# A change to a kernel

A Trainium2 kernel in raw Bass. Each change is traced through the code before it is run; then its result is given, and at the end why.

## The inputs

From the reference program:

~~~python
kernel_name = 'mk_gnn_resnorm_d1_gnn_r32_ce6c53'
~~~

The reference program's inputs, by name, type and shape:

~~~text
x: float32 [3125, 128]
src: int32 [53125]
dst: int32 [53125]
edge_attr_64: float32 [53125, 64]
L0_gnn_u: float32 [1, 4]
L0_gnn_W1: float32 [192, 128]
L0_gnn_b1: float32 [128]
L0_gnn_g1: float32 [128]
L0_gnn_be1: float32 [128]
L0_gnn_W2: float32 [256, 256]
L0_gnn_b2: float32 [256]
L0_gnn_g2: float32 [256]
L0_gnn_be2: float32 [256]
L0_gnn_Wl: float32 [256, 128]
L0_gnn_bl: float32 [128]
~~~

## The kernel

This version passes the check below. Parts that the changes do not touch are left out, as marked.

~~~python
from contextlib import ExitStack
import concourse.bass as bass
from concourse import mybir
F32 = mybir.dt.float32
BF16 = mybir.dt.bfloat16
I32 = mybir.dt.int32
ALU = mybir.AluOpType
ACT = mybir.ActivationFunctionType
AX_X = mybir.AxisListType.X
P = 128
EPS = 1e-5
TINY = 1e-20
TILES = 4
GROUP = TILES * P
U = 4
KEEP = 3
WIN = 64
BEYOND = 64
WIDE = 256
EARLY = 3
QUAD = 32
ROWS0 = 2
ROWS1 = 20
PAIRS1 = 16
NODEQ = 2
def node_tiles(i):
    return 2 if ROWS0 <= i < PAIRS1 else 1 if ROWS0 <= i < ROWS1 else 0
def gnn_kernel(nc, E, x, xt, src, src_rows, dst, dst_rows, ea, W1, b1, g1, be1, W2, b2, g2, be2, Wl, bl, out):
    N, F = x.shape
    NI, FE = ea.shape[0], ea.shape[1] // 2
    H2 = W2.shape[1] // P
    NT = 25
    PN = N // NT
    NG = NI * U
    assert F == P and FE * 2 == P and NT * PN == N and H2 == 2
    assert (NG - 1) * GROUP < E <= NG * GROUP
    YROWS = 25 * P
    NB = (N + WIDE) // WIDE
    NAGG = NB * WIDE
    assert NAGG >= N + WIN and NI % 2 == 0
    CH = 4 * PN
    CHUNKS = [(c, min(CH, N - c)) for c in range(0, N, CH)]
    NC = len(CHUNKS)
    DVE_MEAN = 2
    DVE_RELU = 4
    DVE_NORM = [0, 0, 0, 0, 2, 2, 1]
    BATCH = [(t, min(4, NT - t)) for t in range(0, NT, 4)]
    XLOADS = [BATCH[0:1], BATCH[1:2], BATCH[2:4], BATCH[4:]]
    YSAVES = [BATCH[0:2], BATCH[2:4], BATCH[4:6], BATCH[6:]]
    ytab = nc.dram_tensor("ytab", (YROWS, F), F32, kind="Internal").ap()
    h2x_dram = nc.dram_tensor("h2x_dram", (P, H2, N), F32, kind="Internal").ap()
    spill = nc.dram_tensor("spill", (NI, P, TILES * F), F32, kind="Internal").ap()
    rc_dram = nc.dram_tensor("rc_dram", (N,), F32, kind="Internal").ap()
    hot_dram = nc.dram_tensor("hot_dram", (NI, P, U * TILES * WIN), BF16, kind="Internal").ap()
    ctx = ExitStack()
    with ctx:
        def sb(name, shape, dt=F32):
            return ctx.enter_context(nc.sbuf_tensor(name, shape, dt))
        def pb(name, shape):
            return ctx.enter_context(nc.psum_tensor(name, shape, F32))
        def sem(name):
            return ctx.enter_context(nc.semaphore(name))
        GF = TILES * F
        res = sb("res", [P, NI * KEEP * GF])
        work = sb("work", [P, 6, GF])
        away = [work[:, 0, :], work[:, 1, :]]
        folded = [work[:, 3, 2 * F:3 * F], work[:, 3, 3 * F:4 * F]]
        gdiag = work[:, 3, 3 * F:4 * F]
        mx = work[:, 0:4, :]
        onesf = work[:, 3, F:2 * F]
        back = work[:, 4, :]
        work2 = sb("work2", [P, 4, TILES * WIN])
        eat = [work2[:, :, :].rearrange("p q e -> p (q e)"), work[:, 4:6, :].rearrange("p a f -> p (a f)")]
# ... lines 74 to 77 left out
        hotb2 = work[:, 5, :].bitcast(BF16).rearrange("p (q w) -> p q w", q=U)
        agg = sb("agg", [P, NAGG])
        cnt = sb("cnt", [P, NAGG])
        srci = sb("srci", [P, TILES, NG], I32)
# ... lines 82 to 96 left out
        RCN = NI // 2 - 5
        XTP = NT // RCN
        RCP = 5
        RCW = N // RCP
        CUTS = [(0, PN // 16 * 16), (PN // 16 * 16, PN)]
        NODEIN = 16 * ((H2 + len(CUTS)) * (RCN + 1) + 3 + 3 * H2)
        TAB = 16 * (len(CUTS) * len(YSAVES) + 1)
# ... lines 104 to 106 left out
        giota = hotb[:, :, :].rearrange("p q w -> p (q w)").bitcast(F32)
        at = NI * KEEP * GF
        def tail(n):
            nonlocal at
            at -= n
            return res[:, at:at + n]
        ysb = tail(NT * F)
        NODES = range(ROWS0, ROWS1)
        NODEAT = [P * sum(node_tiles(m) for m in range(i)) for i in range(ROWS1 + 1)]
        srcz = tail(NODEAT[-1] // 2).bitcast(BF16)
        TAB0 = at
        xt0 = tail(N)
        XT0 = at
        dsti = tail(TILES * NG)
        drow = tail(GROUP)
# ... lines 122 to 129 left out
        near = 0
        def head(n):
            nonlocal near
            near += n
            return res[:, near - n:near]
        h2 = head(H2 * N)
        xn = head(NT * F)
        w2 = head(H2 * P)
        wl = head(H2 * F)
        blr = head(F)
        zo = head(NT * F)
        h2r = head(H2 * N)
        z = head(NT * F)
        bs2 = head(NC * 6)
        sm2 = head(2 * NC)
        junk = head(4 * CH)
        bs3 = head(NT * 6)
        mv3 = head(NT * 2)
        rs3 = head(NT)
        nm3 = head(NT)
        colh = head(16)
        mv2 = head(2 * H2)
        assert H2 * N + NT * F + (H2 + H2 + 1) * P <= 9 * KEEP * GF and near <= (NI - 3) * KEEP * GF
        XP = 20
        XW = XP * NT
        XSTEPS = [(h, k, min(XP, PN - k)) for k in range(0, PN, XP) for h in range(H2)]
        w2x = agg[:, 0:H2 * P]
        h2x = agg[:, 3 * GF:3 * GF + XW]
        xgt = [agg[:, (1 + k) * GF:(2 + k) * GF] for k in range(2)]
        sq = [agg[:, (4 + k) * GF:(5 + k) * GF] for k in range(2)]
        assert XW <= 512 and len(XSTEPS) <= XT0 // (KEEP * GF) - 1
        psT = [pb(f"psT{i}", [P, 512]) for i in range(2)]
        psH = [pb(f"psH{i}", [P, GF]) for i in range(2)]
        psC = [pb(f"psC{i}", [P, GF]) for i in range(2)]
        psS = pb("psS", [P, 512])
        psX = pb("psX", [P, 512])
        psA = [psH[0], psH[1], psC[0], psC[1]]
        psP = [psH[0], psH[1], psT[0], psC[1]]
        gram = psT[0][:, F:2 * F]
        iotap = psC[0][:, U * WIN:(U + 1) * WIN]
        nodep = psC[0][0:PN, (U + 1) * WIN:(U + 1) * WIN + NT]
        NODECUT = [(t, t + 5) for t in range(0, NT, 5)]
        NB5 = len(NODECUT)
        NODEROWS = 12
        srcn = res[:, NODEROWS * KEEP * GF:NODEROWS * KEEP * GF + NODEAT[-1]]
        LONE = TAB0 - NT * P
        lone_hot = res[:, LONE:TAB0]
        pair_hot = res[:, LONE - 2 * NT * P:LONE]
        assert LONE - 2 * NT * P >= PAIRS1 * KEEP * GF and LONE >= ROWS1 * KEEP * GF
        assert NODEROWS * KEEP * GF + NODEAT[-1] <= PAIRS1 * KEEP * GF
        def node_chunk(i, b):
            t0, t1 = NODECUT[b]
            w = node_tiles(i) * P
            return (pair_hot if i < PAIRS1 else lone_hot)[0:PN, t0 * w:t1 * w]
        PRODUCTS = [(0, q) for q in range(U)] + [(1, 0)]
        for i in range(1, NI):
            order = [(i, 1), (i, 2), (i, 3)] + ([(i + 1, 0)] if i + 1 < NI else [])
            PRODUCTS += order if i not in NODES else order[1:] + order[:1]
        def products_through(i, q):
            return PRODUCTS.index((i, q)) + 1
        negu = psX[:, 0:F].unsqueeze(1).broadcast_to([P, TILES, F])
        COLS = [(k, min(512, NAGG - k)) for k in range(0, NAGG, 512)]
        psK = [psT[1], psC[0], psH[0]]
        assert NG <= P and WIN * U <= 512
        BANK = [psT[0], psT[1], psS] + psA
        s_x = [sem(f"x_loaded{k}") for k in range(len(XLOADS))]
        s_w1x = sem("w1x_loaded")
        s_w = sem("w_loaded")
        s_rows = sem("dst_loaded")
        s_src = sem("src_loaded")
        s_node = sem("node_numbers_ready")
        s_srcb = sem("src_rows_spread")
        s_srcz = sem("src_rows_less_partition")
        consts_kept = sem("constants_in_psum")
        nhot_ready = sem("node_onehots_ready")
        nhot_used = sem("node_onehots_used")
        rows_kept = sem("node_rows_turned_copied")
        rows_added = sem("node_rows_added")
        s_cols = sem("cols_loaded")
        s_ident = sem("ident_ready")
        s_pool = sem("pool_chain")
        s_wsgn = sem("w1_signed")
        s_dv = sem("dve_chain")
        s_rowf = sem("rows_as_float")
        s_rowt = sem("rows_turned")
        s_idx = sem("indices_ready")
        s_wide = sem("widest_window_ready")
        s_yps = sem("y_psum")
        s_ysb = sem("y_ready")
        s_zr = sem("zeros_ready")
        s_tab = sem("table_written")
        x_ps = sem("w2_x_psum")
        x_out = sem("w2_x_copied")
        x_saved = sem("w2_x_saved")
        ea_loaded = [sem(f"ea_loaded{i}") for i in range(2)]
        prod_ready = sem("ea_product_ready")
        gathered = [[sem(f"gathered{p}_{i}") for i in range(U)] for p in range(2)]
        x_gathered = [sem(f"x_rows_gathered{i}") for i in range(EARLY)]
        xg_turned = sem("x_rows_turned")
# ... lines 229 to 295 left out
        def c(i, n=1):
            return col[:, i:i + n]
        def resg(i, q):
            return res[:, bass.ds((i * KEEP + q) * GF, GF)]
        def slot(i, par, q):
            return resg(i, q) if q < KEEP else away[par]
        def tiles(g):
            return g.rearrange("p (j f) -> p j f", j=TILES)
        def first(i, q, back_by):
            return isinstance(i, int) and U * i + q < back_by
        def normalise(act, b, zv, zov):
            t0, n = BATCH[b]
            act.wait_ge(s_ln, b + 1)
            for t in range(t0, t0 + n - DVE_NORM[b]):
                act.activation(zov[:, t, :], zv[:, t, :], ACT.Identity, bias=nm3[0:PN, t:t + 1],
                               scale=rs3[0:PN, t:t + 1]).then_inc(s_zo, 1)
        def counts_out(q):
            q.dma_start(cntc[0:PN, :], cnt[0:1, 0:N]).then_inc(s_cc, 16)
        def counts_to_dram(q):
            q.wait_ge(s_rc, 2)
            q.dma_start(rc_dram.rearrange("(p t) -> p t", t=NT), cntc[0:PN, :]).then_inc(s_rcd, 16)
        def counts_back(q, k):
            if k == 0:
                q.wait_ge(s_rcd, 16)
                q.wait_ge(agg_set, 2)
            cut = slice(k * RCW, (k + 1) * RCW)
            q.dma_start(cnt[:, cut], rc_dram[cut].partition_broadcast(P)).then_inc(s_rcb, 16)
        def invert_counts(dve):
            dve.wait_ge(s_cc, 16)
            dve.tensor_scalar(cntc[0:PN, :], cntc[0:PN, :], 1.0, None, ALU.max).then_inc(s_rc, 1)
            dve.wait_ge(s_rc, 1)
            dve.reciprocal(cntc[0:PN, :], cntc[0:PN, :]).then_inc(s_rc, 1)
        def general(dve, resg):
            iota0, now = giota[:, 0:WIDE], giota[:, WIDE:2 * WIDE]
            dve.tensor_copy(work[0:1, 2, 0:NG], basei[0:1, :]).then_inc(g_base, 1)
            dve.wait_ge(agg_set, 2)
            dve.memset(agg[:, :], 0.0)
            dve.memset(cnt[:, :], 0.0)
            dve.wait_ge(hot_back[0], 16)
# ... lines 335 to 339 left out
            with dve.Fori(0, NI) as i:
                for q in range(U):
                    g = U * i + q
                    if q == KEEP:
                        dve.wait_ge(g_back, 16 * (i + 1))
                    dve.tensor_tensor(tiles(mx[:, 0, :]), tiles(resg(i, q) if q < KEEP else back), negu, ALU.max
                                      ).then_inc(g_m, 1)
                    dve.wait_ge(g_iota, (NB + 1) * g + 1)
                    dve.tensor_copy(now, iota0).then_inc(g_iota, 1)
                    with dve.Fori(0, NB) as b:
# ... lines 350 to 356 left out
                        dve.wait_ge(g_summed, NB * g + b + 1)
                        a = agg[:, bass.ds(b * WIDE, WIDE)]
                        n = cnt[:, bass.ds(b * WIDE, WIDE)]
                        dve.tensor_tensor(a, a, psH[0][:, 0:WIDE], ALU.add)
                        dve.tensor_tensor(n, n, psH[1][:, 0:WIDE], ALU.add).then_inc(g_added, 1)
                        dve.wait_ge(g_added, NB * g + b + 1)
            none = res[:, NI * KEEP * GF - NAGG:NI * KEEP * GF]
            dve.tensor_scalar(none, cnt[:, :], 0.0, None, ALU.is_equal).then_inc(g_added, 1)
            dve.wait_ge(g_added, NB * NG + 1)
            dve.sem_inc(s_masked, 1)
            dve.tensor_scalar(none, none, c(C_U), -1.0, ALU.mult, ALU.mult).then_inc(g_added, 1)
            dve.wait_ge(g_added, NB * NG + 2)
            dve.tensor_tensor(agg[:, :], agg[:, :], none, ALU.add)
            invert_counts(dve)
            dve.drain().then_inc(sums_over, 1)
        block = ctx.enter_context(nc.Block())
        @block.sync
        def _(sp):
# ... lines 375 to 388 left out
            def load_ea(i, par):
                if not first(i, 0, 2 * U):
                    sp.wait_ge(prod_ready, max(products_through(i - 2, q) for q in range(U)))
                sp.dma_start(eat[par], ea[bass.ds(i, 1), :, :].rearrange("i p e -> (i p) e")).then_inc(ea_loaded[par], 16)
            def spill_out(i, par):
                sp.wait_ge(h_ready, U * i + U)
                sp.dma_start(spill[bass.ds(i, 1), :, :].rearrange("a p f -> (a p) f"), away[par]).then_inc(spilled[par], 16)
# ... lines 396 to 405 left out
            for k, v in enumerate((g2, be2, b2)):
                for h in range(H2):
                    sp.dma_start(k2[:, 2 * k + h:2 * k + h + 1],
                                 v[h * P:(h + 1) * P].rearrange("(p a) -> p a", a=1)).then_inc(s_nodein, 16)
# ... lines 410 to 419 left out
            def load_hot(i, par):
                sp.dma_start((hotb, hotb2)[par][:, :, :].rearrange("p q w -> p (q w)"),
                             hot_dram[bass.ds(i, 1), :, :].rearrange("a p w -> (a p) w")
                             ).then_inc(hot_back[par], 16)
            def load_back(i):
                sp.wait_ge(m_ready, U * i + 1)
                sp.sem_inc(slot_passed, 1)
                sp.wait_ge(reload, 16 * (i + 1))
                sp.sem_inc(slot_passed, 1)
                sp.dma_start(resg(i, 0), spill[bass.ds(i + 1, 1), :, :].rearrange("a p f -> (a p) f")
                             ).then_inc(reload, 16)
            h2v = h2.rearrange("p (h t c) -> p h t c", h=H2, t=NT)
            xnv2 = xn[0:PN, :].rearrange("p (t f) -> p t f", t=NT)
            def load_nodes(k, half):
                for h in range(H2 if half == 0 else 0):
                    sp.dma_start(h2v[:, h, bass.ds(k * XTP, XTP), :],
                                 h2x_dram[:, h, bass.ds(k * XTP * PN, XTP * PN)].rearrange("p (t c) -> p t c", c=PN)
                                 ).then_inc(s_nodein, 16)
                if half == 1:
                    for a, b in CUTS:
                        sp.dma_start(xnv2[a:b, bass.ds(k * XTP, XTP), :],
                                     x[bass.ds(k * XTP * PN, XTP * PN), :].rearrange("(t p) f -> p t f", p=PN)[a:b]
                                     ).then_inc(s_nodein, 16)
            def load_rest():
                for h in range(H2):
                    sp.dma_start(h2v[:, h, RCN * XTP:NT, :],
                                 h2x_dram[:, h, RCN * XTP * PN:N].rearrange("p (t c) -> p t c", c=PN)
                                 ).then_inc(s_nodein, 16)
                for a, b in CUTS:
                    sp.dma_start(xnv2[a:b, RCN * XTP:NT, :],
                                 x[RCN * XTP * PN:N, :].rearrange("(t p) f -> p t f", p=PN)[a:b]).then_inc(s_nodein, 16)
            def load_weights():
                sp.dma_start(w2, W2[F:2 * F, :]).then_inc(s_nodein, 16)
                sp.dma_start(wl.rearrange("p (k c) -> p k c", k=H2), Wl.rearrange("(k p) c -> p k c", k=H2)
                             ).then_inc(s_nodein, 16)
                sp.dma_start(blr[0:PN, :], bl.partition_broadcast(PN)).then_inc(s_nodein, 16)
# ... lines 456 to 460 left out
            sp.wait_ge(prod_ready, NG)
            sp.dma_start(back, spill[0, :, :]).then_inc(reload, 16)
            load_hot(1, 1)
            spill_out(NI - 1, 1)
# ... lines 465 to 468 left out
                def load_step(i, par):
                    sp.wait_ge(hotf_ready, U * (i - 1))
                    sp.sem_inc(slot_passed, 1)
                    load_hot(i, par)
                    load_back(i - 1)
# ... lines 474 to 486 left out
            with sp.Else():
                sp.wait_ge(reload, 16)
                sp.dma_start(back, spill[0, :, :]).then_inc(g_back, 16)
                with sp.Fori(1, NI) as i:
                    sp.wait_ge(g_m, U * i)
                    sp.sem_inc(slot_passed, 1)
                    sp.dma_start(back, spill[bass.ds(i, 1), :, :].rearrange("a p f -> (a p) f")
                                 ).then_inc(g_back, 16)
                sp.wait_ge(g_m, NG)
# ... lines 496 to 502 left out
                        load_nodes(k, half)
                load_weights()
                load_rest()
            ov = out.rearrange("(t p) f -> p t f", p=PN)
            zov = zo[0:PN, :].rearrange("p (t f) -> p t f", t=NT)
            for b, (t, n) in enumerate(BATCH):
                by_dve = sum(DVE_NORM[:b + 1])
                sp.wait_ge(s_zo, t + n - by_dve)
                if by_dve:
                    sp.wait_ge(s_zod, by_dve)
                for c0, c1 in CUTS:
                    sp.dma_start(ov[c0:c1, t:t + n, :], zov[c0:c1, t:t + n, :]).then_inc(s_out, 16)
            sp.wait_ge(s_out, 16 * len(CUTS) * len(BATCH))
        @block.gpsimd
        def _(pool):
            pool.memset(ident[:, :], 0.0).then_inc(s_pool, 1)
            pool.wait_ge(s_pool, 1)
            pool.affine_select(out=ident[:, :], in_=ident[:, :], compare_op=ALU.not_equal, fill=1.0, base=0,
                               pattern=[[-1, P]], channel_multiplier=1).then_inc(s_ident, 1)
            pool.memset(zeros, 0.0).then_inc(s_zr, 1)
            pool.iota(iota[:, :], [[1, WIN]], base=0, channel_multiplier=0,
                      allow_small_or_imprecise_dtypes=True)
            pool.iota(nodeid, [[1, NT]], base=0, channel_multiplier=NT,
                      allow_small_or_imprecise_dtypes=True).then_inc(s_node, 1)
            pool.memset(onesb[:, :], 1.0)
            pool.memset(onesf, 1.0).then_inc(s_onesf, 1)
            pool.memset(ones[:, :], 1.0)
            pool.memset(epsc[:, :], EPS)
            pool.drain().then_inc(s_set, 1)
            def gather_x(q):
                rows = slot(0, 0, q)
                for j in range(TILES):
                    pool.indirect_dma_start(
                        rows[:, j * F:(j + 1) * F], None, x,
                        bass.IndirectOffsetOnAxis(ap=srci[:, j, q:q + 1], axis=0)
                    ).then_inc(x_gathered[q], 16)
            def gather(i, q):
                g = U * i + q
                if g >= U:
                    pool.wait_ge(h_ready, g - 3)
                if i >= 2 and q == KEEP:
                    pool.wait_ge(spilled[i % 2], 16 * (i // 2))
                if (i + 1) * KEEP * GF > XT0 and q == 0:
                    pool.wait_ge(x_ps, len(XSTEPS))
                if (i + 1) * KEEP * GF > TAB0 and q == 0:
                    pool.wait_ge(nhot_used, NB5 * len(NODES))
                rows = res[:, (i * KEEP + q) * GF:(i * KEEP + q + 1) * GF] if q < KEEP else away[i % 2]
                for j in range(node_tiles(i) if q == NODEQ else 0, TILES):
                    pool.indirect_dma_start(
                        rows[:, j * F:(j + 1) * F], None, ytab,
                        bass.IndirectOffsetOnAxis(ap=srci[:, j, g:g + 1], axis=0)
                    ).then_inc(gathered[i % 2][q], 16)
            pool.wait_ge(s_src, 16)
            for q in range(EARLY):
                if q == EARLY - 1:
                    pool.wait_ge(s_yps, len(BATCH))
                gather_x(q)
            pool.wait_ge(s_tab, TAB)
            pool.wait_ge(s_idx, 1)
            for i in range(NI):
                for q in range(EARLY if i == 0 else 0, U):
                    gather(i, q)
            def add_window(i, q):
                g = U * i + q
                base = nc.values_load(basei[0:1, bass.ds(g, 1)], engines=(mybir.EngineType.Pool,), min_val=0,
                                      max_val=N, skip_runtime_bounds_check_because="dst holds node numbers")
                pool.wait_ge(wsum_ready, g + 1)
                if not first(i, q, 1):
                    pool.wait_ge(agg_added, g)
                w = agg[:, bass.ds(base, WIN)]
                pool.tensor_tensor(w, w, wsum[:, q, :], ALU.add).then_inc(agg_added, 1)
            pool.wait_ge(s_wide, 1)
            wide = pool.value_load(rowi[0:1, 0:1], min_val=0, max_val=N)
            with pool.If(wide < WIN):
                pool.wait_ge(agg_set, 3)
                for i in range(2):
                    for q in range(U):
                        add_window(i, q)
                with pool.Fori(1, NI // 2) as k:
                    for i in (2 * k, 2 * k + 1):
                        for q in range(U):
                            add_window(i, q)
                pool.wait_ge(agg_added, NG)
                pool.sem_inc(sums_over, 1)
            pool.wait_ge(sums_over, 1)
            pool.wait_ge(s_rcb, 16 * RCP)
            for c0, cw in CHUNKS[DVE_MEAN:]:
                pool.tensor_tensor(agg[:, c0:c0 + cw], agg[:, c0:c0 + cw], cnt[:, c0:c0 + cw], ALU.mult
                                   ).then_inc(s_meanp, 1)
        @block.tensor
        def _(pe):
            pe.wait_ge(s_ident, 1)
            def spread_bases():
                pe.wait_ge(s_rowf, 2)
                pe.matmul(psT[0][:, 0:NG], drowb[0:NG, :], ident[0:NG, 0:NG], start=True, stop=True)
                pe.transpose(psT[1][0:1, 0:NG], rowst[0:NG, 2:3], ident[0:NG, 0:NG]).then_inc(s_rowt, 1)
            xtv = xt0.rearrange("f (t p) -> f t p", t=NT)
            LISTS = len(BATCH) - 1
# ... lines 601 to 615 left out
            def product(i, par, nth, q):
                g = U * i + q
                if q == 0:
                    pe.wait_ge(ea_loaded[par], 16 * nth)
                pe.wait_ge(h_ready, g - U + 1)
                more = q == NODEQ and i in NODES
                for b in range(2):
                    last = pe.matmul(psP[q][:, b * 2 * F:(b + 1) * 2 * F], ea_cols(par, q, b),
                                     w1e[:, :, :].rearrange("p a f -> p (a f)"), start=(b == 0 or not more),
                                     stop=not more)
                last.then_inc(prod_ready, 1)
            def node_rows(i):
                w = node_tiles(i) * P
                pe.wait_ge(h_ready, U * (i - 1) + 2)
                for b, (t0, t1) in enumerate(NODECUT):
                    pe.wait_ge(nhot_ready, NB5 * (i - ROWS0) + b + 1)
                    for t in range(t0, t1):
                        k = (t - t0) * w
                        last = pe.matmul(psP[1][:, 0:w], ysb[0:PN, t * F:(t + 1) * F], node_chunk(i, b)[:, k:k + w],
                                         start=(t == 0), stop=(t == NT - 1))
                    last.then_inc(nhot_used, 1)
            def rows_back(i):
                pe.wait_ge(rows_kept, i - ROWS0 + 1)
                for j in range(node_tiles(i)):
                    last = pe.matmul(psP[NODEQ][:, j * F:(j + 1) * F], rowst_sb[:, j * P:(j + 1) * P], ident[:, :],
                                     start=False, stop=(j == node_tiles(i) - 1))
                last.then_inc(rows_added, 1)
            def ea_cols(par, q, b):
                at = (q * 2 + b) * P
                return eat[par][:, at:at + P]
            def turn_first(q):
                if q < EARLY:
                    pe.wait_ge(x_gathered[q], 64)
                    if q >= 2:
                        pe.wait_ge(xg_copied, q - 1)
                    for j in range(TILES):
                        last = pe.transpose(psC[q % 2][:, j * P:(j + 1) * P], slot(0, 0, q)[:, j * F:(j + 1) * F],
                                            ident[:, :])
                    last.then_inc(xg_turned, 1)
            def product_first(q):
# ... lines 656 to 660 left out
                for b in range(2):
                    last = pe.matmul(psP[q][:, b * 2 * F:(b + 1) * 2 * F], ea_cols(0, q, b),
                                     w1e[:, :, :].rearrange("p a f -> p (a f)"), start=(b == 0), stop=(q >= EARLY and b == 1))
                if q < EARLY:
                    pe.wait_ge(xg_copied, q + 1)
# ... lines 666 to 669 left out
            def counts(i, par):
                pe.wait_ge(hotb_ready, i + 1)
                if i:
                    pe.wait_ge(cnt_placed, i)
                    pe.wait_ge(x_out, min(i, len(XSTEPS)))
                for j in range(TILES):
                    last = pe.matmul(psT[1][:, 0:U * WIN].rearrange("p (q w) -> p q w", q=U), onesb[:, :],
                                     hot[par][:, :, j * WIN:(j + 1) * WIN], start=(j == 0), stop=(j == TILES - 1))
                last.then_inc(cnt_ps, 1)
            def x_product(m):
                h, k, n = XSTEPS[m]
                pe.wait_ge(cnt_placed, m + 1)
                pe.matmul(psT[1][:, 0:n * NT].rearrange("o (p t) -> o p t", t=NT), w2x[:, h * P:(h + 1) * P],
                          xtv[:, :, k:k + n].rearrange("f t p -> f p t"), start=True, stop=True).then_inc(x_ps, 1)
            def edge_step(i, par, nth):
                if i in NODES:
                    node_rows(i)
                else:
                    product(i, par, nth, 1)
                if i <= len(XSTEPS):
# ... lines 690 to 694 left out
                counts(i, par)
                if i in NODES:
                    pe.wait_ge(rows_kept, i - ROWS0 + 1)
                    product(i, par, nth, 1)
                    rows_back(i)
# ... lines 700 to 717 left out
            def stay_awake(n):
                for _ in range(n):
                    pe.matmul(psH[1][:, 0:P], ident[:, :], ident[:, :], start=True, stop=True)
# ... lines 721 to 736 left out
            def window_sum(i, q):
                g = U * i + q
                pe.wait_ge(m_ready, g + 1)
                pe.wait_ge(hotf_ready, g + 1)
                if not first(i, q, 4):
                    pe.wait_ge(wsum_ready, g - 3)
                for j in range(TILES):
                    n = min(WIN + BEYOND, (TILES - j) * WIN)
                    last = pe.matmul(psA[q][:, 0:n], mx[:, q, j * F:(j + 1) * F], hotf[:, q, j * WIN:j * WIN + n],
                                     start=(j == 0), stop=(j == TILES - 1))
                last.then_inc(summed, 1)
# ... lines 748 to 769 left out
            pe.wait_ge(s_w2s, 1)
            for h in range(H2):
                last = pe.matmul(psX[:, 2 * F + h:2 * F + h + 1], w2[:, h * P:(h + 1) * P], c(C_U), start=True,
                                 stop=True)
            last.then_inc(s_w2s, 1)
            prods = [(n, h) for n in range(NC) for h in range(H2)]
            for k, (n, h) in enumerate(prods):
                c0, cw = CHUNKS[n]
                if n < DVE_MEAN:
                    pe.wait_ge(s_mean, n + 1)
                else:
                    pe.wait_ge(s_meanp, n + 1 - DVE_MEAN)
                if k >= len(BANK):
                    pe.wait_ge(s_h2, k - len(BANK) + 1)
                pe.matmul(BANK[k % len(BANK)][:, 0:cw], w2[:, h * P:(h + 1) * P], agg[:, c0:c0 + cw], start=True,
                          stop=True).then_inc(s_h2ps, 1)
            def bias(b):
                for t in range(BATCH[b][1]):
                    pe.matmul(BANK[b][0:PN, t * F:(t + 1) * F], ident[0:PN, 0:PN], blr[0:PN, :], start=(t == 0),
                              stop=False)
            pe.wait_ge(s_h2, len(prods))
            pe.wait_ge(s_nodein, NODEIN)
            for b in range(4):
                bias(b)
            assert len(BATCH) <= len(BANK)
            for b, (t0, n) in enumerate(BATCH):
                pe.wait_ge(s_h2r, b + 1 if b < DVE_RELU else H2 * (b + 1) - DVE_RELU)
                pe.wait_ge(s_h2rd, min(b + 1, DVE_RELU))
                for t in range(n):
                    o = BANK[b][0:PN, t * F:(t + 1) * F]
                    for h in range(H2):
                        n0 = h * N + (t0 + t) * PN
                        last = pe.matmul(o, h2r[:, n0:n0 + PN], wl[:, h * F:(h + 1) * F], start=False,
                                         stop=(t == n - 1 and h == H2 - 1))
                last.then_inc(s_ops, 1)
                if 1 <= b < len(BATCH) - 3:
                    bias(b + 3)
        @block.scalar
        def _(act):
# ... lines 809 to 816 left out
            def x_rows_out(q):
                act.wait_ge(xg_turned, q + 1)
                if q >= 2:
                    act.wait_ge(prod_ready, q - 1)
                act.activation(xgt[q % 2], psC[q % 2][:, :], ACT.Copy).then_inc(xg_copied, 1)
            def squares(i, q):
                g = U * i + q
                act.wait_ge(h_ready, g + 1)
                act.activation(sq[g % 2], slot(i, i % 2, q), ACT.Square).then_inc(sq_ready, 1)
            def hot_out(i, par):
                act.wait_ge(hotb_ready, i + 1)
                act.dma_start(hot_dram[bass.ds(i, 1), :, :].rearrange("a p w -> (a p) w"),
                              hot[par][:, :, :].rearrange("p q w -> p (q w)")).then_inc(hot_saved[par], 16)
            def x_product_out(m):
                h, k, n = XSTEPS[m]
                act.wait_ge(x_ps, m + 1)
                if m:
                    act.wait_ge(x_saved, 16 * m)
                act.activation(h2x[:, 0:n * NT], psT[1][:, 0:n * NT], ACT.Copy).then_inc(x_out, 1)
                act.wait_ge(x_out, m + 1)
                act.dma_start(h2x_dram[:, h, k * NT:(k + n) * NT], h2x[:, 0:n * NT]).then_inc(x_saved, 16)
            def place_counts(i):
                bases = [nc.values_load(basei[0:1, bass.ds(U * i + q, 1)], engines=(mybir.EngineType.Activation,),
                                        min_val=0, max_val=N,
                                        skip_runtime_bounds_check_because="dst holds node numbers") for q in range(U)]
                act.wait_ge(cnt_ps, i + 1)
                if i:
                    act.wait_ge(cnt_placed, i)
                for q in range(U):
                    r = QUAD * q
                    last = act.activation(cnt[r:r + 1, bass.ds(bases[q], WIN)],
                                          psT[1][r:r + 1, q * WIN:(q + 1) * WIN], ACT.Copy)
                last.then_inc(cnt_placed, 1)
            def whole_counts(n):
                c0, cw = COLS[n]
                act.wait_ge(cnt_summed, n + 1)
                act.activation(cnt[:, c0:c0 + cw], psK[n % len(psK)][:, 0:cw], ACT.Copy).then_inc(cnt_whole, 1)
# ... lines 854 to 866 left out
            def rows_out(i):
                w = node_tiles(i) * P
                act.wait_ge(nhot_used, NB5 * (i - ROWS0 + 1))
                act.activation(rowst_sb[:, 0:w], psP[1][:, 0:w], ACT.Copy).then_inc(rows_kept, 1)
            for i in range(1, NI - 1):
                if i in NODES:
                    rows_out(i)
                if i <= len(XSTEPS):
# ... lines 875 to 890 left out
            def mark_edgeless(half):
                if half == 0:
                    act.wait_ge(cnt_whole, len(COLS))
                    act.wait_ge(x_saved, 16 * len(XSTEPS))
                else:
                    act.wait_ge(sq_summed, 2)
                cut = slice(half * NAGG // 2, (half + 1) * NAGG // 2)
                act.activation(agg[:, cut], cnt[:, cut], ACT.Relu, bias=ones[:, :], scale=-1.0).then_inc(agg_set, 1)
            mark_edgeless(0)
            mark_edgeless(1)
# ... lines 901 to 905 left out
            def hot_rows(i, q, par, uses):
                g = U * i + q
                if q == 0:
                    act.wait_ge(hot_back[par], 16 * uses)
                if not first(i, q, 4):
                    act.wait_ge(summed, g - 3)
                act.activation(hotf[:, q, :], (hotb, hotb2)[par][:, q, :], ACT.Copy).then_inc(hotf_ready, 1)
            def window_out(i, q):
                g = U * i + q
                act.wait_ge(summed, g + 1)
                if not first(i, q, 4):
                    act.wait_ge(agg_added, g - 3)
                act.activation(wsum[:, q, :], psA[q][:, 0:WIN], ACT.Copy).then_inc(wsum_ready, 1)
            def spread_step(i, par, uses):
                for q in range(U):
                    hot_rows(i, q, par, uses)
                    if q >= 2:
                        window_out(i, q - 2)
                    elif not (isinstance(i, int) and i == 0):
                        window_out(i - 1, q + 2)
            act.wait_ge(prod_ready, NG)
# ... lines 927 to 934 left out
            for n, (c0, cw) in enumerate(CHUNKS):
                act.wait_ge(s_h2, H2 * (n + 1))
                hc = h2[:, N + c0:N + c0 + cw]
                if n >= 2:
# ... lines 939 to 949 left out
            def relu(n):
                c0, cw = CHUNKS[n]
                for h in range(H2 if n >= DVE_RELU else 1):
                    act.activation(h2r[:, h * N + c0:h * N + c0 + cw], h2[:, h * N + c0:h * N + c0 + cw], ACT.Relu,
                                   bias=colh[:, 12 + h:13 + h], scale=colh[:, 10 + h:11 + h]).then_inc(s_h2r, 1)
# ... lines 955 to 964 left out
        def _(dve):
            chain = [0]
            def link(ins):
                chain[0] += 1
                ins.then_inc(s_dv, 1)
                dve.wait_ge(s_dv, chain[0])
# ... lines 971 to 996 left out
            dve.wait_ge(s_rowt, 1)
            link(dve.tensor_tensor(loc[:, :, :], loc[:, :, :], psT[0][:, 0:NG].unsqueeze(1).broadcast_to([P, TILES, NG]),
                                   ALU.subtract))
            link(dve.tensor_reduce(rowc[0:1, 0:1], psT[1][0:1, 0:NG], AX_X, ALU.max))
            dve.tensor_copy(lows, psT[0][0:1, 0:NG])
            link(dve.tensor_copy(basei[0:1, :], psT[0][0:1, 0:NG]))
            link(dve.tensor_tensor(highs, psT[1][0:1, 0:NG], lows, ALU.add))
            dve.memset(col[:, C_M:C_M + 1], 0.0).then_inc(s_idx, 1)
            link(dve.tensor_tensor(highs[:, 0:NG - U], highs[:, 0:NG - U], lows[:, U:NG], ALU.subtract))
            link(dve.tensor_reduce(rowc[0:1, 1:2], highs[:, 0:NG - U], AX_X, ALU.max))
            link(dve.tensor_scalar(rowc[0:1, 1:2], rowc[0:1, 1:2], float(WIN), rowc[0:1, 0:1], ALU.add, ALU.max))
            dve.tensor_copy(rowi[0:1, 0:1], rowc[0:1, 1:2]).then_inc(s_wide, 1)
            def onehots(i):
                if i >= 2:
                    dve.wait_ge(hot_saved[i % 2], 16 * (i // 2))
                    dve.wait_ge(cnt_ps, i - 1)
                columns = iota[:, :] if i < 2 else iotap
                dve.tensor_tensor(hot[i % 2][:, :, :].rearrange("p q (j w) -> p q j w", j=TILES),
                                  columns.unsqueeze(1).unsqueeze(1).broadcast_to([P, U, TILES, WIN]),
                                  loc[:, :, U * i:U * (i + 1)].rearrange("p j q -> p q j").unsqueeze(3).broadcast_to(
                                      [P, U, TILES, WIN]), ALU.is_equal).then_inc(hotb_ready, 1)
            def make_h(i, par, nth, q):
                g = U * i + q
                dve.wait_ge(prod_ready, products_through(i, q))
                if i == 0 and q < EARLY:
                    dve.tensor_copy(slot(i, par, q), psP[q][:, :]).then_inc(h_ready, 1)
                    return
                tables = [m for m in range(par, i + 1, 2) if m or q >= EARLY]
                dve.wait_ge(gathered[par][q], sum(16 * (TILES - (node_tiles(m) if q == NODEQ else 0)) for m in tables))
                h = slot(i, par, q)
                if q == NODEQ and i in NODES:
                    w = node_tiles(i) * F
                    dve.wait_ge(rows_added, i - ROWS0 + 1)
                    dve.tensor_tensor(h[:, w:GF], psP[q][:, w:GF], h[:, w:GF], ALU.add)
                    dve.tensor_copy(h[:, 0:w], psP[q][:, 0:w]).then_inc(h_ready, 1)
                    return
                dve.tensor_tensor(h, psP[q][:, :], h, ALU.add).then_inc(h_ready, 1)
            def node_onehots(i, batches):
                if i not in NODES:
                    return
                w = node_tiles(i) * P
                if i == PAIRS1 and batches[0] == 0:
                    dve.wait_ge(x_ps, len(XSTEPS))
                for b in batches:
                    t0, t1 = NODECUT[b]
                    if i not in (ROWS0, PAIRS1):
                        dve.wait_ge(nhot_used, NB5 * (i - 1 - ROWS0) + b + 1)
                    dve.tensor_tensor(node_chunk(i, b).rearrange("p (t e) -> p t e", t=t1 - t0),
                                      srcz[0:PN, NODEAT[i]:NODEAT[i] + w].unsqueeze(1).broadcast_to([PN, t1 - t0, w]),
                                      nodep[:, t0:t1].unsqueeze(2).broadcast_to([PN, t1 - t0, w]), ALU.is_equal
                                      ).then_inc(nhot_ready, 1)
            def sum_h(i, par, q):
                dve.wait_ge(h_ready, U * i + q + 1)
                last = dve.tensor_tensor(psS[:, :], slot(i, par, q), psS[:, :], ALU.add)
                if i == NI - 1:
                    last.then_inc(h_summed, 1)
            def sum_sq(g):
                dve.wait_ge(sq_ready, g + 1)
                last = dve.tensor_tensor(psX[:, :], sq[g % 2], psX[:, :], ALU.add)
                if g >= NG - 3:
                    last.then_inc(sq_summed, 1)
            def fold(k, ps):
                dve.tensor_reduce(folded[k], ps[:, :].rearrange("p (j f) -> p f j", j=TILES), AX_X, ALU.add
                                  ).then_inc(s_folded, 1)
            def edge_step(i, par, nth):
                for q in range(U):
                    make_h(i, par, nth, q)
                    sum_h(i, par, q)
                    if U * i + q:
                        sum_sq(U * i + q - 1)
                    if q == 0:
                        if i == 1:
                            keep_in_psum()
                            node_onehots(ROWS0, (0, 1, 2))
                        node_onehots(i + 1, (3, 4))
                    if q == 1:
                        onehots(i + 1)
                    if q == 2 and i:
                        node_onehots(i + 2, (0,))
                    if q == 3 and i:
                        node_onehots(i + 2, (1, 2))
            def keep_in_psum():
                dve.wait_ge(xg_copied, EARLY)
                dve.wait_ge(s_node, 1)
                dve.tensor_copy(iotap, iota[:, :])
                dve.tensor_scalar(nodep, nodeid[0:PN, :], nodeid[0:PN, 0:1], -1.0, ALU.subtract, ALU.mult
                                  ).then_inc(consts_kept, 1)
                dve.wait_ge(consts_kept, 1)
                dve.wait_ge(s_srcz, 1)
            def last_step(i, par, nth):
                for q in range(U - 1):
                    make_h(i, par, nth, q)
                    sum_h(i, par, q)
                    sum_sq(U * i + q - 1)
                dve.wait_ge(h_summed, U - 1)
                fold(0, psS)
                dve.wait_ge(sq_summed, 1)
                sum_sq(NG - 2)
                dve.wait_ge(sq_summed, 2)
                fold(1, psX)
                make_h(i, par, nth, U - 1)
            dve.wait_ge(s_set, 1)
            dve.wait_ge(s_idx, 1)
            onehots(0)
            for i in range(NI - 1):
                edge_step(i, i % 2, i // 2 + 1)
            last_step(NI - 1, 1, NI // 2)
            def bn(ins):
                bnc[0] += 1
                ins.then_inc(s_bn1, 1)
                dve.wait_ge(s_bn1, bnc[0])
            bnc = [0]
            dve.wait_ge(s_wide, 1)
            wide = dve.value_load(rowi[0:1, 0:1], min_val=0, max_val=N)
            dve.wait_ge(s_folded, 3)
            bn(dve.scalar_tensor_tensor(out=gdiag, in0=gram, scalar=1.0 / E, in1=ident[:, :], op0=ALU.mult,
                                        op1=ALU.mult))
            dve.tensor_scalar(c(C_M), psT[0][:, 0:1], 1.0 / E, None, ALU.mult)
            bn(dve.tensor_reduce(c(C_Q), gdiag, AX_X, ALU.add))
            bn(dve.scalar_tensor_tensor(out=c(C_Q), in0=psT[0][:, 1:2], scalar=1.0 / E, in1=c(C_Q), op0=ALU.mult,
                                        op1=ALU.add))
            bn(dve.scalar_tensor_tensor(out=c(C_V), in0=c(C_M), scalar=c(C_M), in1=c(C_Q), op0=ALU.mult,
                                        op1=ALU.subtract))
            bn(dve.tensor_scalar(c(C_V), c(C_V), -1.0, 0.0, ALU.mult, ALU.max))
            bn(dve.tensor_tensor(c(C_M), c(C_M), c(C_B1), ALU.add))
            bn(dve.tensor_tensor(c(C_M), c(C_B1), c(C_M), ALU.subtract))
# ... lines 1123 to 1132 left out
            def maxes(i, q):
                g = U * i + q
                if not first(i, q, 4):
                    dve.wait_ge(summed, g - 3)
                if q < KEEP:
                    hin = resg(i, q)
                else:
                    dve.wait_ge(reload, 16 * (i + 1))
                    hin = back if isinstance(i, int) and i == 0 else resg(i - 1, 0)
                dve.tensor_tensor(tiles(mx[:, q, :]), tiles(hin), negu, ALU.max).then_inc(m_ready, 1)
            def sum_step(i):
                for q in range(U):
                    maxes(i, q)
            with dve.If(wide < WIN):
                sum_step(0)
                dve.wait_ge(agg_set, 2)
                dve.tensor_scalar(agg[:, :], agg[:, :], c(C_U), -1.0, ALU.mult, ALU.mult).then_inc(agg_set, 1)
                sum_step(1)
                invert_counts(dve)
# ... lines 1152 to 1159 left out
            for c0, cw in CHUNKS[:DVE_MEAN]:
                dve.tensor_tensor(agg[:, c0:c0 + cw], agg[:, c0:c0 + cw], cnt[:, c0:c0 + cw], ALU.mult
                                  ).then_inc(s_mean, 1)
            bsv = bs2.rearrange("p (n s) -> p n s", s=6)
            for n, (c0, cw) in enumerate(CHUNKS):
                for h in range(H2):
                    k = H2 * n + h
                    dve.wait_ge(s_h2ps, k + 1)
                    hc = h2[:, h * N + c0:h * N + c0 + cw]
                    dve.tensor_tensor(hc, BANK[k % len(BANK)][:, 0:cw], hc, ALU.add).then_inc(s_h2, 1)
                dve.wait_ge(s_h2, H2 * n + 1)
                dve.bn_stats(bsv[:, n, :], h2[:, c0:c0 + cw]).then_inc(s_h2st, 1)
            dve.wait_ge(s_w2s, 2)
            dve.tensor_tensor(k2[:, 4:6], k2[:, 4:6], psX[:, 2 * F:2 * F + H2], ALU.add)
            dve.wait_ge(s_h2st, NC)
            dve.bn_aggr(mv2[:, 0:2], bs2)
# ... lines 1176 to 1180 left out
            def b2n(ins):
                bn2[0] += 1
                ins.then_inc(s_bn2, 1)
                dve.wait_ge(s_bn2, bn2[0])
# ... lines 1185 to 1191 left out
            b2n(dve.tensor_tensor(colh[:, 10:12], colh[:, 10:12], k2[:, 0:2], ALU.mult))
            for h in range(H2):
                last = dve.scalar_tensor_tensor(out=colh[:, 12 + h:13 + h], in0=colh[:, 14 + h:15 + h],
                                                scalar=colh[:, 10 + h:11 + h], in1=k2[:, 2 + h:3 + h], op0=ALU.mult,
                                                op1=ALU.add)
            b2n(last)
            dve.wait_ge(s_h2, NC * H2)
            for k in range(DVE_RELU + 1):
                for part, n in ((0, k), (1, k - 1)):
                    if not 0 <= n < DVE_RELU:
                        continue
                    c0, cw = CHUNKS[n]
                    hc = h2[:, N + c0:N + c0 + cw]
                    if part == 0:
                        dve.tensor_scalar(hc, hc, colh[:, 11:12], colh[:, 13:14], ALU.mult, ALU.add
                                          ).then_inc(s_h2n, 1)
                    else:
                        dve.wait_ge(s_h2n, n + 1)
                        dve.tensor_scalar(h2r[:, N + c0:N + c0 + cw], hc, 0.0, None, ALU.max).then_inc(s_h2rd, 1)
# ... lines 1211 to 1213 left out
            def out_relu(b):
                t0, n = BATCH[b]
                dve.wait_ge(s_ops, b + 1)
                dve.scalar_tensor_tensor(out=z[0:PN, t0 * F:(t0 + n) * F], in0=BANK[b][0:PN, 0:n * F], scalar=0.0,
                                         in1=xn[0:PN, t0 * F:(t0 + n) * F], op0=ALU.max, op1=ALU.add).then_inc(s_z, 1)
            def row_stats(b):
                t0, n = BATCH[b]
                dve.wait_ge(s_z, b + 1)
                for t in range(t0, t0 + n):
                    ins = dve.bn_stats(b3[:, t, :], zv[:, t, :])
                ins.then_inc(s_rst, 1)
            def join_stats(b):
                t0, n = BATCH[b]
                dve.wait_ge(s_rst, b + 1)
                for t in range(t0, t0 + n):
                    ins = dve.bn_aggr(m3[:, t, :], b3[:, t, :])
                ins.then_inc(s_rag, 1)
            def rstd(b):
                t0, n = BATCH[b]
                dve.wait_ge(s_sqrt3, b + 1)
                dve.reciprocal(rs3[0:PN, t0:t0 + n], rs3[0:PN, t0:t0 + n]).then_inc(s_rs, 1)
            def shift(b):
                t0, n = BATCH[b]
                dve.wait_ge(s_rs, b + 1)
                dve.scalar_tensor_tensor(out=nm3[0:PN, t0:t0 + n], in0=m3[:, t0:t0 + n, 0], scalar=-1.0,
                                         in1=rs3[0:PN, t0:t0 + n], op0=ALU.mult, op1=ALU.mult).then_inc(s_ln, 1)
            zov = zo[0:PN, :].rearrange("p (t f) -> p t f", t=NT)
            def normalise_last(b):
                t0, n = BATCH[b]
                dve.wait_ge(s_ln, b + 1)
                for t in range(t0 + n - DVE_NORM[b], t0 + n):
                    dve.tensor_scalar(zov[:, t, :], zv[:, t, :], rs3[0:PN, t:t + 1], nm3[0:PN, t:t + 1], ALU.mult,
                                      ALU.add).then_inc(s_zod, 1)
            NBT = len(BATCH)
            for b in range(NBT + 2):
# ... lines 1249 to 1251 left out
                for step, batch in steps:
                    if 0 <= batch < NBT:
                        step(batch)
                if b >= 2 and DVE_NORM[b - 2]:
                    normalise_last(b - 2)
_INS = ['x', 'src', 'dst', 'edge_attr_64', 'L0_gnn_W1', 'L0_gnn_b1', 'L0_gnn_g1', 'L0_gnn_be1', 'L0_gnn_W2',
        'L0_gnn_b2', 'L0_gnn_g2', 'L0_gnn_be2', 'L0_gnn_Wl', 'L0_gnn_bl']
def kernel(**inputs):
# ... lines 1260 to 1266 left out
    N, F = x.shape
    E, FE = ea.shape
    NT = 25
    NG = -(-E // GROUP)
    def whole_groups(a, fill):
        return np.concatenate([a, np.full((NG * GROUP - E,) + a.shape[1:], fill, a.dtype)])
    src, dst, ea = whole_groups(src, N), whole_groups(dst, N), whole_groups(ea, 0)
    laid = {
# ... lines 1275 to 1277 left out
        'src_rows': np.concatenate([src.reshape(NG // U, U, P, TILES)[i, NODEQ, :, j]
                                    for i in range(ROWS0, ROWS1) for j in range(node_tiles(i))]),
        'dst': dst.reshape(NG, P, TILES).transpose(1, 2, 0),
        'dst_rows': dst.reshape(NG, GROUP),
        'edge_attr': ea.reshape(NG // U, U, P, 2, 2, FE).transpose(0, 4, 5, 1, 3, 2).reshape(NG // U, 2 * FE, U * 2 * P),
    }
    laid.update((name, given[name]) for name in _INS[4:])
    for name, a in laid.items():
        a = np.ascontiguousarray(a)
        arrays[f"in_{name}"] = a
        args.append(nc.dram_tensor(f"in_{name}", a.shape, mybir.dt.from_np(a.dtype), kind="ExternalInput").ap())
    shape = inputs['x'].shape
    args.append(nc.dram_tensor("out_dram", shape, F32, kind="ExternalOutput").ap())
    gnn_kernel(nc, E, *args)
    r = run(nc, [arrays], core_ids=[0])
    return r.results[0]["out_dram"]
~~~

## The check

Each version is built for the chip and then run in the instruction-level simulator with its race detector on. The run must end, and the outputs must be finite and agree with the reference within bounds. A version can fail by a data race, a semaphore race, a deadlock, NaN or inf, wrong values, a read of memory that it has not written, or a refusal by the build. The simulator fills memory that was never written with NaN and refuses most reads of bytes that still belong to an earlier tile.

## Change 1, to the kernel above

~~~diff
--- before.py
+++ after.py
@@ -20,11 +20,11 @@
 EARLY = 3
 QUAD = 32
 ROWS0 = 2
-ROWS1 = 20
+ROWS1 = 21
 PAIRS1 = 16
 NODEQ = 2
 def node_tiles(i):
-    return 2 if ROWS0 <= i < PAIRS1 else 1 if ROWS0 <= i < ROWS1 else 0
+    return 2 if ROWS0 <= i < ROWS1 else 0
 def gnn_kernel(nc, E, x, xt, src, src_rows, dst, dst_rows, ea, W1, b1, g1, be1, W2, b2, g2, be2, Wl, bl, out):
     N, F = x.shape
     NI, FE = ea.shape[0], ea.shape[1] // 2
@@ -172,15 +172,16 @@
         NB5 = len(NODECUT)
         NODEROWS = 12
         srcn = res[:, NODEROWS * KEEP * GF:NODEROWS * KEEP * GF + NODEAT[-1]]
-        LONE = TAB0 - NT * P
-        lone_hot = res[:, LONE:TAB0]
-        pair_hot = res[:, LONE - 2 * NT * P:LONE]
-        assert LONE - 2 * NT * P >= PAIRS1 * KEEP * GF and LONE >= ROWS1 * KEEP * GF
+        CHUNK = 10 * P
+        pair_hot = res[:, XT0 - NB5 * CHUNK:XT0]
+        RING = ((ROWS1 - 1) * KEEP + 1) * GF
+        ring_hot = [res[:, RING:RING + CHUNK], res[:, RING + CHUNK:RING + 2 * CHUNK], agg[:, H2 * P:H2 * P + CHUNK]]
+        assert XT0 - NB5 * CHUNK >= PAIRS1 * KEEP * GF and XT0 <= RING and RING + 2 * CHUNK <= TAB0
         assert NODEROWS * KEEP * GF + NODEAT[-1] <= PAIRS1 * KEEP * GF
         def node_chunk(i, b):
-            t0, t1 = NODECUT[b]
-            w = node_tiles(i) * P
-            return (pair_hot if i < PAIRS1 else lone_hot)[0:PN, t0 * w:t1 * w]
+            if i < PAIRS1:
+                return pair_hot[0:PN, b * CHUNK:(b + 1) * CHUNK]
+            return ring_hot[(NB5 * (i - PAIRS1) + b) % 3][0:PN, :]
         PRODUCTS = [(0, q) for q in range(U)] + [(1, 0)]
         for i in range(1, NI):
             order = [(i, 1), (i, 2), (i, 3)] + ([(i + 1, 0)] if i + 1 < NI else [])
@@ -545,6 +546,8 @@
                 if (i + 1) * KEEP * GF > XT0 and q == 0:
                     pool.wait_ge(x_ps, len(XSTEPS))
                 if (i + 1) * KEEP * GF > TAB0 and q == 0:
+                    pool.wait_ge(nhot_used, NB5 * len(NODES))
+                if (i, q) == (ROWS1 - 1, 1):
                     pool.wait_ge(nhot_used, NB5 * len(NODES))
                 rows = res[:, (i * KEEP + q) * GF:(i * KEEP + q + 1) * GF] if q < KEEP else away[i % 2]
                 for j in range(node_tiles(i) if q == NODEQ else 0, TILES):
@@ -1039,8 +1042,9 @@
                     dve.wait_ge(x_ps, len(XSTEPS))
                 for b in batches:
                     t0, t1 = NODECUT[b]
-                    if i not in (ROWS0, PAIRS1):
-                        dve.wait_ge(nhot_used, NB5 * (i - 1 - ROWS0) + b + 1)
+                    back = NB5 if i < PAIRS1 else 3
+                    if i != ROWS0 and (i, b // 3) != (PAIRS1, 0):
+                        dve.wait_ge(nhot_used, NB5 * (i - ROWS0) + b + 1 - back)
                     dve.tensor_tensor(node_chunk(i, b).rearrange("p (t e) -> p t e", t=t1 - t0),
                                       srcz[0:PN, NODEAT[i]:NODEAT[i] + w].unsqueeze(1).broadcast_to([PN, t1 - t0, w]),
                                       nodep[:, t0:t1].unsqueeze(2).broadcast_to([PN, t1 - t0, w]), ALU.is_equal
@@ -1068,13 +1072,16 @@
                         if i == 1:
                             keep_in_psum()
                             node_onehots(ROWS0, (0, 1, 2))
-                        node_onehots(i + 1, (3, 4))
+                        node_onehots(i + 1, (3, 4) if i + 1 < PAIRS1 else (1, 2))
                     if q == 1:
                         onehots(i + 1)
                     if q == 2 and i:
-                        node_onehots(i + 2, (0,))
+                        if i + 1 >= PAIRS1:
+                            node_onehots(i + 1, (3, 4))
+                        if i + 2 < PAIRS1:
+                            node_onehots(i + 2, (0,))
                     if q == 3 and i:
-                        node_onehots(i + 2, (1, 2))
+                        node_onehots(i + 2, (1, 2) if i + 2 < PAIRS1 else (0,))
             def keep_in_psum():
                 dve.wait_ge(xg_copied, EARLY)
                 dve.wait_ge(s_node, 1)
~~~

### Trace

1. Hunks in order.
 - Constants: `ROWS1` 20→21, and `node_tiles` gives 2 for every step 2..20. This resizes `NODEAT`, `srcz`, `srcn` and the host's `src_rows`, and moves `TAB0`, `XT0` and all later tails.
 - Buffers: `pair_hot` now ends at `XT0`. `lone_hot` becomes a ring of three chunks, two in `res` and one in `agg[:, 256:1536]`.
 - Pool: `gather(20, 1)` gets a wait on `nhot_used`.
 - DVE: reuse distance is `back` (5 or 3 chunks).
 - DVE: the slots of `edge_step` where one-hots are made change for steps 16..20.

2. Sizes. `GF`=512, so one edge step takes `KEEP * GF`=1536 columns. The old tail was 3200 (`ysb`) + 2048 (`srcz`, 32 tiles), so `TAB0`=1536·NI−5248. The old assert `LONE - 2 * NT * P >= 24576` needs 1536·NI ≥ 39424, so NI ≥ 26. With NI even, 28 would make `res` 172032 bytes; `work`, `work2`, `agg` and `cnt` for an N near 3100 add about 43000, past the roughly 208 KiB (212992 bytes) that the Trainium skill's SBUF page leaves usable. So NI=26, `res` has 39936 columns, and NG=104.

3. New addresses. `NODEAT[-1]`=19·2·128=4864 and `srcz` takes 2432, so `TAB0`=39936−3200−2432=34304 and `XT0`=34304−N. `RING`=(20·3+1)·512=31232. The assert asks for N ≥ 3072 (`XT0 <= RING`) and N ≤ 3328. NT·PN=N with PN ≤ 128 gives N ≤ 3200. N=3125 with E=53125 fits every printed assert (103·512 < 53125 ≤ 104·512). With N=3125, `XT0`=31179, and `RING + 2 * CHUNK`=33792 ≤ 34304. `srcn` ends at 18432+4864=23296 ≤ 24576. `len(XSTEPS)`=14 ≤ 31179//1536−1=19. The asserts hold there; an N below 3072 would stop the build instead.

4. `srcn` now reaches into step 15's q0 slot (23040..23552). Does a gather overwrite it early? `gather(15, 0)` waits `h_ready` 57, and DVE passes `dve.wait_ge(s_srcz, 1)` in step 1 before that. Closed. The tails in the lines between 122 and 129 are left out, so their contents are not judged.

5. Host and gather counts. `src_rows` uses the same `node_tiles`, 38 tiles. `gather` starts at `j = node_tiles(i)` for `NODEQ`, and `make_h` sums `16 * (TILES - node_tiles(m))`. Step 20 q2 gathers two tiles and takes two from `rows_back`. These agree.

6. Ring reuse. Chunk n=5(i−16)+b uses entry n%3. `node_onehots` waits `NB5 * (i - ROWS0) + b + 1 - 3`, exactly the use of chunk n−3. For (16,3): 70+3+1−3=71, the use of (16,0). For (18,2): 80+3−3=80, the use of (17,4). For (20,4): 90+5−3=92, the use of (20,1). Chunks (16,0..2) skip the wait, and (16,0) waits `x_ps` 14 first, which covers `xt0` under ring entries 0 and 1. Closed by `dve.wait_ge(x_ps, len(XSTEPS))`.

7. Ring entry 2, `agg[:, 256:1536]`, covers both `xgt` buffers but not `w2x` (0..256), `h2x` (1536 on) or `sq` (2048 on). `xgt` is used by the first products; PE reaches `x_ps` 14 after them. Later `mark_edgeless(0)` writes here; it waits `cnt_whole`, whose producer in turn waits `cnt_summed`. The printed lines do not show the latter's increment, but it totals all counts and belongs after the edge steps. No fault shown. Any other tenant of `agg[:, 256:512]` would be in left-out lines.

8. Could the three-deep ring deadlock? In DVE step 19 q2, (20,3) waits 91, the use of (20,0). PE's `node_rows(20)` needs `h_ready` 78, done by `make_h(19, 1)`, and (20,0) was made at step 18 q3. PE must first finish step 19: its product (19,3) needs `h_ready` 76 and (20,0) needs 77, both met. Likewise (16,3) at step 15 q2 needs 71, and `node_rows(16)` needs `h_ready` 62, met by `make_h(15, 1)`. `gather(20, 1)` waits 95, which depends on step 19's gathers, earlier on the Pool queue. No cycle in the printed lines.

9. Gathers over the ring. Slot (20,1) begins at 61·512=31232=`RING`. The new wait for 5·19=95 precedes it, and later gathers follow on Pool. Slot (20,0), 30720..31232, overlaps `xt0` from 31179; the `x_ps` wait applies because 32256 > 31179. Closed.

10. Gathers over `pair_hot`. It now spans `XT0 - 6400`..`XT0` = 24779..31179. Slot (16,0) is 24576..25088, and slot (16,1) begins at 25088. The old start was 39936−8448−6400=25088, exactly the start of (16,1). So the move places 309 columns of the first chunk inside slot (16,0). What orders `gather(16, 0)` behind the reads of `node_rows(15)`?

11. The writer: g=64, so `pool.wait_ge(h_ready, g - 3)` asks for 61, meaning `make_h(15, 0)`. The other conditions of `gather` do not fire: 17·1536=26112 is below `XT0`, and q is 0. The earlier `gather(15, 3)` waits only `h_ready` 60 and the spill of step 13.

12. The reader: `node_rows(15)` multiplies by `node_chunk(15, 0)` = columns 24779..26059, partitions 0..124 for PN=125. It waits `h_ready` 58 and `nhot_ready`. Does `h_ready` 61 imply those matmuls are over? `make_h(15, 0)` waits `products_through(15, 0)`. `PRODUCTS` for step 14 is (14,2), (14,3), (15,0), (14,1), so (15,0) is finished in PE step 14, before `node_rows(15)`. Earlier DVE work, `make_h(14, 2)`, waits `rows_added` 13, which is `rows_back(14)`, also step 14. The one-hots made in step 14 are (15,3..4) at q0, waiting for uses by `node_rows(14)`, and (16,0) at q3, which skips `nhot_used`. Nothing points at `node_rows(15)`.

13. The first signal after those reads that Pool sees is `h_ready` 62: `make_h(15, 1)` needs product (15,1), issued after `node_rows(15)`. That protects (16,1), where the old buffer began, but not (16,0). Gather tile j=1 (24704..24832) crosses 24779, and j=2 and j=3 lie wholly inside the chunk. The overlap holds for every allowed N: 27904−N with N ≥ 3072 is at most 24832, below 25088. The assert only checks the start of slot 16, so it does not catch this. The Trainium skill's overview page says engines run in parallel and only semaphores order them, and here no semaphore does. Part of `edge_step` on PE is left out, but a wait there could not order Pool behind the reads of `node_rows(15)`.

14. Weighing. The build asserts pass for the size that fits, and the ring itself is consistently guarded. The fault met first is the Pool gather of step 16 q0 writing bytes of `pair_hot` that PE may still be reading for step 15. It is unordered on every schedule, so the race detector should report it; overwritten one-hots could also give wrong values, but after the race. The remaining alternative is an assert if N were below 3072. The forecast is a data race.

Verdict before the run: it fails with a data race (chance of passing: 6 in 100).

### Result

The version failed with a data race.

~~~text
RaceCondition: Single-core race (core 0)
WRITE(res) without proper synchronization with prior op READ(res) which is PE instruction #599, but this WRITE is only synchronized with PE instructions through #598. The current op is SDMA packets on SWDGE queue 0 (qPoolDynamic) engines 0,1,2,3,4,5,6,7,8,9,10,11,12,13,14,15 (#229 on engine 0).
Prior Instruction I-2917 :  PE Matmult wait:S[node_onehots_ready]>=66 out=[dt.float32@psH1_set:[[512, 128], [1, 256]]] in=[dt.float32@res_set+24779:[[39936, 125], [1, 256]], dt.float32@res_set+36736:[[39936, 125], [1, 128]]] start_tensor_calc=True stop_tensor_calc=False tile_size=(128, 128) tile_position=(0, 0) 
Current Instruction I-1303 :  PL DMACopy out=[dt.float32@res_set+24704:[[39936, 128], [1, 128]]] in=[dt.float32@ytab_set:[[128, 3200], [1, 128]], dt.int32@srci_set+168:[[416, 128], [1, 1]], R[Pool_last_index_1301]] queue=qPoolDynamic mode=Copy oob_is_err=True cce_op=AluOpType.bypass single_packet=False ant_dge_precooked=False  update:S[gathered0_0]+=16
~~~

## Trying a fix

Steps 10 to 13 found this: PE #599 reads chunk (15, 0) at `res_set+24779`, and the racing DMA fills tile j=1 of `gather(16, 0)` at 24704. Pool needs that chunk's use, `nhot_used` 5·13+1=66; moving `pair_hot` up would enter `xt0`.

~~~diff
--- before.py
+++ after.py
@@ -548,4 +548,6 @@
                 if (i + 1) * KEEP * GF > TAB0 and q == 0:
                     pool.wait_ge(nhot_used, NB5 * len(NODES))
+                if (i, q) == (PAIRS1, 0):
+                    pool.wait_ge(nhot_used, NB5 * (PAIRS1 - 1 - ROWS0) + 1)
                 if (i, q) == (ROWS1 - 1, 1):
                     pool.wait_ge(nhot_used, NB5 * len(NODES))
~~~

Count 66 is signalled by the last matmul on chunk (15, 0), the only chunk that slot (16, 0) reaches; `gather(16, 1)` still has `h_ready` 62. The new wait closes no cycle: `node_rows(15)` needs `h_ready` 58 and one-hots made earlier, and every gather of step 15 precedes the wait on Pool. The remaining risk is a later fault that the first one hid, likely around the ring's third entry in `agg`, whose neighbours lie partly in left-out lines. Chance of passing: 83 in 100.

The patched version passed the check.

The pass confirms that waiting for `nhot_used` 66 removes the reported race and that nothing hidden behind it fails the check; the patched version was not run on a chip. The patch cures the fault. It gives up the overlap of `gather(16, 0)` with the reads of chunk (15, 0), and it also holds back tile j=0, which ends at 24704, short of the chunk. No other printed place needs mending.

## Why change 1 failed

A gather may overwrite columns that hold one-hots only after a semaphore count that follows the last matmul that reads those columns; the `h_ready` count that the gather already waits for need not be such a count. The Trainium skill's overview says engines are ordered only by semaphores, so on a chip too gathered rows could replace one-hots still to be read.

In the first kernel `pair_hot` began where slot (16, 1) begins, so slot (16, 0) was disjoint from it, and the gather into (16, 1) already waited for product (15, 1), which PE issues after `node_rows(15)`.

The trace in hindsight. The forecast was right. Step 10 found the overlap, and steps 11 to 13 decided it by showing that `h_ready` 61 does not cover `node_rows(15)`; these four hold.

The message confirms the size that step 3 used: a chunk start of 24779 makes N 3125, and the `srci` row of 416 makes NG 104, so the asserts hold. The patched version's pass bears out, for the simulator, steps 7 and 8 on the `agg` ring entry and on deadlock. Steps 4 and 7 rested partly on left-out lines. The trace named no certain second fault.

To carry over. When a scratch buffer moves within a shared region, recompute which gather slots it overlaps, and check that the gather into each of them is ordered after the last read of the columns it overwrites. An assert against the start of a slot does not show that.
